# ViT tower kernel: hand-over of the last token group, job order inside the attention groups, and start-up order of the attention stage

A Trainium2 kernel in raw Bass, reviewed for correctness before it was run.

## The reference

~~~python
import numpy as np
import jax
import jax.numpy as jnp
def _softmax(x, axis=-1):
    return jax.nn.softmax(x, axis=axis)
def _gelu(x):
    return jax.nn.gelu(x, approximate=True)
def _silu(x):
    return jax.nn.silu(x)
def _sigmoid(x):
    return jax.nn.sigmoid(x)
def _layernorm(x, axis=-1, eps=1e-05):
    m = jnp.mean(x, axis=axis, keepdims=True)
    v = jnp.var(x, axis=axis, keepdims=True)
    return (x - m) / jnp.sqrt(v + eps)
def _scatter_add(tgt, idx, src, axis=0):
    return tgt.at[idx].add(src)
def _segment_sum(src, seg, n):
    return jax.ops.segment_sum(src, seg, n)
kernel_name = 'mk_vit_tower_cls_d1_tok_img768_r4_6aee12'
def setup_inputs(seed: int=0):
    np.random.seed(seed)
    _w = jnp.asarray
    def _rec_inputs():
        import jax
        import jax.numpy as jnp
        _rk = jax.random.key(seed)
        x = -0.000147625 + 0.999875 * jax.random.normal(jax.random.fold_in(_rk, 1), (64, 3, 224, 224), jnp.float32)
        cls_tok = 0.02 * jax.random.normal(jax.random.fold_in(_rk, 5), (1, 1, 192), jnp.float32)
        return (x, cls_tok)
    x, cls_tok = _rec_inputs()
    def _L0_tok_setup():
        import jax, jax.numpy as jnp
        import numpy as np
        EPS = 1e-05
        P = 16
        def _layernorm(x, gamma, beta):
            mu = jnp.mean(x, axis=-1, keepdims=True)
            var = jnp.mean(jnp.square(x - mu), axis=-1, keepdims=True)
            return (x - mu) * jax.lax.rsqrt(var + EPS) * gamma + beta
        key = jax.random.key(seed)
        ks = jax.random.split(key, 9)
        B, C, H, W = (64, 3, 224, 224)
        dim = 192
        patch_dim = C * P * P
        num_patches = (H // P) ** 2
        img = jax.random.normal(ks[0], (B, C, H, W), dtype=jnp.float32)
        ln1_g = jnp.ones((patch_dim,), jnp.float32)
        ln1_b = jnp.zeros((patch_dim,), jnp.float32)
        W_proj = jax.random.normal(ks[1], (patch_dim, dim), jnp.float32) / np.sqrt(patch_dim)
        b_proj = jnp.zeros((dim,), jnp.float32)
        ln2_g = jnp.ones((dim,), jnp.float32)
        ln2_b = jnp.zeros((dim,), jnp.float32)
        pos_embedding = jax.random.normal(ks[2], (1, num_patches + 1, dim), jnp.float32)
        cls_token = jax.random.normal(ks[3], (1, 1, dim), jnp.float32)
        return {'img': img, 'ln1_g': ln1_g, 'ln1_b': ln1_b, 'W_proj': W_proj, 'b_proj': b_proj, 'ln2_g': ln2_g, 'ln2_b': ln2_b, 'pos_embedding': pos_embedding, 'cls_token': cls_token}
    _L0_tok_all = _L0_tok_setup()
    _L0_tok_in = {k: v for k, v in _L0_tok_all.items() if k in ('ln1_g', 'ln1_b', 'W_proj', 'b_proj', 'ln2_g', 'ln2_b', 'pos_embedding', 'cls_token')}
    del _L0_tok_all
    def _L0_attn_setup():
        import jax, jax.numpy as jnp
        import numpy as np
        B, N, DIM = (16, 577, 192)
        HEADS, HEAD_DIM = (12, 64)
        QKV_DIM = HEADS * HEAD_DIM
        MAX_REL = 14
        TABLE_ROWS = 2 * MAX_REL + 2
        def _rel_indices(n, max_rel):
            m = n - 1
            side = int(m ** 0.5)
            r = np.arange(m)
            dv = r[None, :] // side - r[:, None] // side
            dh = r[None, :] % side - r[:, None] % side
            iv = np.clip(dv, -max_rel, max_rel) + max_rel + 1
            ih = np.clip(dh, -max_rel, max_rel) + max_rel + 1
            iv = np.pad(iv, ((1, 0), (1, 0)))
            ih = np.pad(ih, ((1, 0), (1, 0)))
            return (jnp.asarray(iv), jnp.asarray(ih))
        key = jax.random.key(seed)
        ks = jax.random.split(key, 8)
        return {'x': jax.random.normal(ks[0], (B, N, DIM), jnp.float32), 'qkv_w': jax.random.normal(ks[1], (3 * QKV_DIM, DIM), jnp.float32) * 0.02, 'proj_w': jax.random.normal(ks[2], (DIM, QKV_DIM), jnp.float32) * 0.02, 'proj_b': jnp.zeros((DIM,), jnp.float32), 'tab_kv': jax.random.normal(ks[3], (TABLE_ROWS, HEAD_DIM), jnp.float32) * 0.02, 'tab_kh': jax.random.normal(ks[4], (TABLE_ROWS, HEAD_DIM), jnp.float32) * 0.02, 'tab_vv': jax.random.normal(ks[5], (TABLE_ROWS, HEAD_DIM), jnp.float32) * 0.02, 'tab_vh': jax.random.normal(ks[6], (TABLE_ROWS, HEAD_DIM), jnp.float32) * 0.02}
    _L0_attn_all = _L0_attn_setup()
    _L0_attn_in = {k: v for k, v in _L0_attn_all.items() if k in ('qkv_w', 'proj_w', 'proj_b', 'tab_kv', 'tab_kh', 'tab_vv', 'tab_vh')}
    del _L0_attn_all
    def _L0_ffn_setup():
        import jax, jax.numpy as jnp
        import numpy as np
        B, T, C = (4, 512, 192)
        E, K = (8, 2)
        def _mlp(x, wfc, wproj):
            h = jnp.square(jax.nn.relu(x @ wfc))
            return h @ wproj
        key = jax.random.key(seed)
        ks = jax.random.split(key, 6)
        s = 0.02
        return {'x': jax.random.normal(ks[0], (B, T, C), jnp.float32), 'w_fc_sh': jax.random.normal(ks[1], (C, C), jnp.float32) * s, 'w_proj_sh': jax.random.normal(ks[2], (C, C), jnp.float32) * s, 'w1': jax.random.normal(ks[3], (E, C, C), jnp.float32) * s, 'w2': jax.random.normal(ks[4], (E, C, C), jnp.float32) * s, 'router_w': jax.random.normal(ks[5], (E, C), jnp.float32) * s, 'balance_bias': jnp.zeros((E,), jnp.float32)}
    _L0_ffn_all = _L0_ffn_setup()
    _L0_ffn_in = {k: v for k, v in _L0_ffn_all.items() if k in ('w_fc_sh', 'w_proj_sh', 'w1', 'w2', 'router_w', 'balance_bias')}
    del _L0_ffn_all
    return {'x': x, 'cls_tok': cls_tok, 'L0_tok_ln1_g': _L0_tok_in['ln1_g'], 'L0_tok_ln1_b': _L0_tok_in['ln1_b'], 'L0_tok_W_proj': _L0_tok_in['W_proj'], 'L0_tok_b_proj': _L0_tok_in['b_proj'], 'L0_tok_ln2_g': _L0_tok_in['ln2_g'], 'L0_tok_ln2_b': _L0_tok_in['ln2_b'], 'L0_tok_pos_embedding': _L0_tok_in['pos_embedding'], 'L0_tok_cls_token': _L0_tok_in['cls_token'], 'L0_attn_qkv_w': _L0_attn_in['qkv_w'], 'L0_attn_proj_w': _L0_attn_in['proj_w'], 'L0_attn_proj_b': _L0_attn_in['proj_b'], 'L0_attn_tab_kv': _L0_attn_in['tab_kv'], 'L0_attn_tab_kh': _L0_attn_in['tab_kh'], 'L0_attn_tab_vv': _L0_attn_in['tab_vv'], 'L0_attn_tab_vh': _L0_attn_in['tab_vh'], 'L0_ffn_w_fc_sh': _L0_ffn_in['w_fc_sh'], 'L0_ffn_w_proj_sh': _L0_ffn_in['w_proj_sh'], 'L0_ffn_w1': _L0_ffn_in['w1'], 'L0_ffn_w2': _L0_ffn_in['w2'], 'L0_ffn_router_w': _L0_ffn_in['router_w'], 'L0_ffn_balance_bias': _L0_ffn_in['balance_bias']}
def reference(x, cls_tok, L0_tok_ln1_g, L0_tok_ln1_b, L0_tok_W_proj, L0_tok_b_proj, L0_tok_ln2_g, L0_tok_ln2_b, L0_tok_pos_embedding, L0_tok_cls_token, L0_attn_qkv_w, L0_attn_proj_w, L0_attn_proj_b, L0_attn_tab_kv, L0_attn_tab_kh, L0_attn_tab_vv, L0_attn_tab_vh, L0_ffn_w_fc_sh, L0_ffn_w_proj_sh, L0_ffn_w1, L0_ffn_w2, L0_ffn_router_w, L0_ffn_balance_bias):
    import jax
    import jax.numpy as jnp
    def _L0_tok_ref(img, ln1_g, ln1_b, W_proj, b_proj, ln2_g, ln2_b, pos_embedding, cls_token):
        import jax, jax.numpy as jnp
        import numpy as np
        EPS = 1e-05
        P = 16
        def _layernorm(x, gamma, beta):
            mu = jnp.mean(x, axis=-1, keepdims=True)
            var = jnp.mean(jnp.square(x - mu), axis=-1, keepdims=True)
            return (x - mu) * jax.lax.rsqrt(var + EPS) * gamma + beta
        B, C, H, Wd = img.shape
        h, w = (H // P, Wd // P)
        x = img.reshape(B, C, h, P, w, P)
        x = jnp.transpose(x, (0, 2, 4, 3, 5, 1)).reshape(B, h * w, P * P * C)
        x = _layernorm(x, ln1_g, ln1_b)
        x = jnp.einsum('bnp,pd->bnd', x, W_proj) + b_proj
        x = _layernorm(x, ln2_g, ln2_b)
        cls = jnp.broadcast_to(cls_token, (B, 1, cls_token.shape[-1]))
        x = jnp.concatenate([cls, x], axis=1)
        x = x + pos_embedding
        return x
    def _L0_attn_ref(x, qkv_w, proj_w, proj_b, tab_kv, tab_kh, tab_vv, tab_vh):
        import jax, jax.numpy as jnp
        import numpy as np
        B, N, DIM = (16, 577, 192)
        HEADS, HEAD_DIM = (12, 64)
        QKV_DIM = HEADS * HEAD_DIM
        MAX_REL = 14
        TABLE_ROWS = 2 * MAX_REL + 2
        def _rel_indices(n, max_rel):
            m = n - 1
            side = int(m ** 0.5)
            r = np.arange(m)
            dv = r[None, :] // side - r[:, None] // side
            dh = r[None, :] % side - r[:, None] % side
            iv = np.clip(dv, -max_rel, max_rel) + max_rel + 1
            ih = np.clip(dh, -max_rel, max_rel) + max_rel + 1
            iv = np.pad(iv, ((1, 0), (1, 0)))
            ih = np.pad(ih, ((1, 0), (1, 0)))
            return (jnp.asarray(iv), jnp.asarray(ih))
        b, n, _ = x.shape
        scale = HEAD_DIM ** (-0.5)
        qkv = (x @ qkv_w.T).reshape(b, n, 3, HEADS, HEAD_DIM).transpose(2, 0, 3, 1, 4)
        q, k, v = (qkv[0], qkv[1], qkv[2])
        attn = jnp.einsum('bhqd,bhkd->bhqk', q, k) * scale
        iv, ih = _rel_indices(n, MAX_REL)
        r_p_k = tab_kv[iv] + tab_kh[ih]
        attn = attn + jnp.einsum('bhqd,qkd->bhqk', q, r_p_k) * scale
        attn = jax.nn.softmax(attn, axis=-1)
        out = jnp.einsum('bhqk,bhkd->bhqd', attn, v)
        r_p_v = tab_vv[iv] + tab_vh[ih]
        out = out + jnp.einsum('bhqk,qkd->bhqd', attn, r_p_v)
        out = out.transpose(0, 2, 1, 3).reshape(b, n, QKV_DIM)
        return out @ proj_w.T + proj_b
    def _L0_ffn_ref(x, w_fc_sh, w_proj_sh, w1, w2, router_w, balance_bias):
        import jax, jax.numpy as jnp
        import numpy as np
        B, T, C = (4, 512, 192)
        E, K = (8, 2)
        def _mlp(x, wfc, wproj):
            h = jnp.square(jax.nn.relu(x @ wfc))
            return h @ wproj
        Bx, Tx, Cx = x.shape
        shared = _mlp(x, w_fc_sh, w_proj_sh)
        xf = x.reshape(-1, Cx)
        logits = xf.astype(jnp.float32) @ router_w.T
        scores = jax.nn.sigmoid(logits)
        _, idx = jax.lax.top_k(scores + balance_bias, K)
        tw = jnp.take_along_axis(scores, idx, axis=-1)
        tw = tw / (tw.sum(-1, keepdims=True) + 1e-20)
        combine = (jax.nn.one_hot(idx, E, dtype=tw.dtype) * tw[..., None]).sum(1)
        h = jnp.square(jax.nn.relu(jnp.einsum('nc,ech->neh', xf, w1)))
        y = jnp.einsum('neh,ehc->nec', h, w2)
        routed = jnp.einsum('nec,ne->nc', y, combine)
        return shared + routed.reshape(Bx, Tx, Cx)
    h = _L0_tok_ref(x, L0_tok_ln1_g, L0_tok_ln1_b, L0_tok_W_proj, L0_tok_b_proj, L0_tok_ln2_g, L0_tok_ln2_b, L0_tok_pos_embedding, L0_tok_cls_token)
    h = jnp.concatenate([jnp.broadcast_to(cls_tok, (h.shape[0], 1, h.shape[2])), h], axis=1)
    h = h + _L0_attn_ref(_layernorm(h, axis=-1), L0_attn_qkv_w, L0_attn_proj_w, L0_attn_proj_b, L0_attn_tab_kv, L0_attn_tab_kh, L0_attn_tab_vv, L0_attn_tab_vh)
    h = h + _L0_ffn_ref(_layernorm(h, axis=-1), L0_ffn_w_fc_sh, L0_ffn_w_proj_sh, L0_ffn_w1, L0_ffn_w2, L0_ffn_router_w, L0_ffn_balance_bias)
    return h
_drawn_inputs = setup_inputs
def setup_inputs(seed=0):
    import zlib
    import numpy as np
    out = dict(_drawn_inputs(seed))
    spreads = {'L0_tok_ln1_g': (1.0, 0.2),
     'L0_tok_ln1_b': (0.0, 0.1),
     'L0_tok_b_proj': (0.0, 0.1),
     'L0_tok_ln2_g': (1.0, 0.2),
     'L0_tok_ln2_b': (0.0, 0.1),
     'L0_attn_proj_b': (0.0, 0.1),
     'L0_ffn_balance_bias': (0.0, 0.603)}
    factors = {'cls_tok': 8.0,
     'L0_attn_qkv_w': 3.663,
     'L0_attn_proj_w': 3.538,
     'L0_attn_tab_kv': 8.0,
     'L0_attn_tab_kh': 8.0,
     'L0_attn_tab_vv': 8.0,
     'L0_attn_tab_vh': 8.0,
     'L0_ffn_w_fc_sh': 3.439,
     'L0_ffn_w_proj_sh': 3.171,
     'L0_ffn_w1': 4.858,
     'L0_ffn_w2': 4.39,
     'L0_ffn_router_w': 7.017}
    for name, (base, spread) in spreads.items():
        noise = np.random.default_rng([zlib.crc32(name.encode()), seed]).standard_normal(out[name].shape)
        drawn = base * np.exp(spread * noise) if base else spread * noise
        out[name] = jnp.asarray(drawn.astype(out[name].dtype))
    for name, factor in factors.items():
        out[name] = (out[name] * factor).astype(out[name].dtype)
    return out
~~~

## The kernel before

This version passed the check below.

Parts that the change does not touch are left out, as marked.

~~~python
import numpy as np
import concourse.bass as bass
from concourse import mybir
from contextlib import ExitStack
fp32 = mybir.dt.float32
fp32r = mybir.dt.float32r
ALU = mybir.AluOpType
ACT = mybir.ActivationFunctionType
AX = mybir.AxisListType
B, CH, IMG, PATCH = 64, 3, 224, 16
SIDE = IMG // PATCH
NTOK = SIDE * SIDE + 2
DIM = 192
PDIM = PATCH * PATCH * CH
HEADS, HD = 12, 64
PAIRS = HEADS // 2
EXPERTS = 8
EPS = 1e-5
SCALE = HD ** -0.5
GB = 8
GROUPS = B // GB
GT = GB * NTOK
HALF = NTOK // 2
TILES = 2 * GB
PRIMED = 1
# ... lines 26 to 37 left out
class Memory:
    def __init__(self, nc, ctx, stage):
        self.nc, self.ctx, self.stage = nc, ctx, stage
    def sb(self, name, shape, dt=fp32):
        return self.ctx.enter_context(self.nc.sbuf_tensor(f"{self.stage}_{name}", shape, dt))
    def bank(self, name):
        return self.ctx.enter_context(self.nc.psum_tensor(f"{self.stage}_{name}", [128, 512], fp32))
    def sem(self, name):
        return self.ctx.enter_context(self.nc.semaphore(f"{self.stage}_{name}"))
def view(ap, dims, offset=0):
    return bass.AP(tensor=ap.tensor, offset=ap.offset + offset, ap=[list(ap.ap[0])] + [list(d) for d in dims])
def make_identity(pool, nc, ident, sem):
    nc.gpsimd.memset(ident[:, :], 0.0).then_inc(sem, 1)
    pool.wait_ge(sem, 1)
    nc.gpsimd.affine_select(out=ident[:, :], in_=ident[:, :], compare_op=ALU.not_equal, fill=1.0, base=0,
                            pattern=[[-1, 128]], channel_multiplier=1).then_inc(sem, 1)
def tokens_stage(nc, x, cls_tok, ln1_g, ln1_b, w_proj, b_proj, ln2_g, ln2_b, pos, cls_token, hidden0):
    P = GB * SIDE
    KC = PDIM // 128
    XROW = PATCH * IMG
    SLOTS = 3
    POOLED = 6
    with ExitStack() as ctx:
        m = Memory(nc, ctx, "tok")
        pixels = m.sb("pixels", [P, SLOTS, CH, XROW])
        normed = m.sb("normed", [P, 2, PDIM])
        patchT = m.sb("patchT", [128, 2, KC, P])
        w = m.sb("w", [128, 2, CH, DIM])
        g1, b1 = m.sb("g1", [128, 2, CH]), m.sb("b1", [128, 2, CH])
        b1x = m.sb("b1x", [128, KC, P])
        bias = m.sb("bias", [P, DIM])
        g2, b2 = m.sb("g2", [P, DIM]), m.sb("b2", [P, DIM])
        posb = m.sb("posb", [P, SIDE, DIM])
        eps = m.sb("eps", [128, 1])
        stat1, mv1 = m.sb("stat1", [P, SIDE, CH, 6]), m.sb("mv1", [P, SIDE, 2])
        rstd1, shift1 = m.sb("rstd1", [P, SIDE, 1]), m.sb("shift1", [P, SIDE, 1])
        stat2, mv2, rstd2 = m.sb("stat2", [P, SIDE, 6]), m.sb("mv2", [P, SIDE, 2]), m.sb("rstd2", [P, SIDE, 1])
        y = m.sb("y", [P, SIDE, DIM])
        rows = m.sb("rows", [P, 2, SIDE, DIM])
        cls = m.sb("cls", [B, 2, DIM])
        clsp = m.sb("clsp", [B, DIM])
        ident = m.sb("ident", [128, 128])
        t_bank = [[m.bank(f"t{v}{i}") for i in range(2)] for v in range(2)]
        y_bank = [m.bank(f"y{v}") for v in range(2)]
        pixels_in = [m.sem(f"pixels_in{s}") for s in range(SLOTS)]
        channel_in = [m.sem(f"channel_in{c}") for c in range(CH)]
        last_normed, last_scaled, last_made = m.sem("last_normed"), m.sem("last_scaled"), m.sem("last_made")
        consts_in, weights_in, ident_made = m.sem("consts_in"), m.sem("weights_in"), m.sem("ident_made")
        eps_made = m.sem("eps_made")
        bias_full, w_scaled = m.sem("bias_full"), m.sem("w_scaled")
        dve_step, pool_step, passed = m.sem("dve_step"), m.sem("pool_step"), m.sem("passed")
        mv1_made, sd1_made, shift1_made = m.sem("mv1_made"), m.sem("sd1_made"), m.sem("shift1_made")
        mv2_made, sd2_made, y_made = m.sem("mv2_made"), m.sem("sd2_made"), m.sem("y_made")
        normed_made, turned, patchT_made, projected = (m.sem("normed_made"), m.sem("turned"), m.sem("patchT_made"),
                                                       m.sem("projected"))
        rows_normed, rows_made = m.sem("rows_normed"), m.sem("rows_made")
        rows_out = [m.sem(f"rows_out{s}") for s in range(2)]
        b1x_made, cls_made, cls_out, posb_made = m.sem("b1x_made"), m.sem("cls_made"), m.sem("cls_out"), m.sem("posb_made")
        x_rows = x.rearrange("b c (r p) w -> c r b (p w)", p=PATCH)
        hid_rows = hidden0[:, 2:NTOK, :].rearrange("b (r w) d -> r b (w d)", w=SIDE)
        WEIGHTS, CONSTS = 4, 2 + 1 + 3
        with nc.Block() as block:
            @block.sync
            def _(sp):
                for s in (*rows_out, turned, patchT_made, y_made, rows_normed):
                    sp.sem_inc(s, PRIMED)
                def load(g):
                    for c in range(CH):
                        sp.dma_start(pixels[:, g % SLOTS, c, :], x_rows[c, :, g * GB:(g + 1) * GB, :]
                                     ).then_inc(pixels_in[g % SLOTS] if g else channel_in[c], 16)
                def store(g, s):
                    sp.wait_ge(rows_made, g + 1)
                    sp.dma_start(hid_rows[:, g * GB:(g + 1) * GB, :], rows[:, s, :, :]).then_inc(rows_out[s], 16)
                for g in range(SLOTS):
                    load(g)
# ... lines 113 to 119 left out
                for made, count, lo, hi in ((rows_made, GROUPS, 0, POOLED), (last_made, 1, POOLED, SIDE)):
                    sp.wait_ge(made, count)
                    sp.dma_start(hid_rows[:, last * GB:(last + 1) * GB, lo * DIM:hi * DIM], rows[:, s, lo:hi, :]).then_inc(rows_out[s], 16)
                for s in range(2):
                    sp.wait_ge(rows_out[s], 16 * (GROUPS // 2 + s) + PRIMED)
            @block.scalar
            def _(act):
# ... lines 127 to 130 left out
                def normalise(s, wv, t):
                    v = wv % 2
                    if wv >= 2:
                        act.wait_ge(turned, t - 1 + PRIMED)
                    px = view(pixels[:, s, 0, :], [[IMG, CH * PATCH], [1, PATCH]], wv * PATCH)
                    nc.scalar.activation(view(normed[:, v, :], [[PATCH, CH * PATCH], [1, PATCH]]), px, ACT.Identity,
                                         bias=shift1[:, wv, :], scale=rstd1[:, wv, :]).then_inc(normed_made, 1)
                deviation1(1)
                for g in range(GROUPS):
# ... lines 140 to 142 left out
                    for wv in range(SIDE):
                        v, t = wv % 2, g * SIDE + wv
                        if wv + 1 < SIDE:
                            normalise(s, wv + 1, t + 1)
                        act.wait_ge(turned, t + 1 + PRIMED)
                        for i in range(2):
                            ins = nc.scalar.activation(patchT[:, v, 3 * i:3 * i + 3, :],
# ... lines 150 to 157 left out
            def _(pool):
# ... lines 159 to 165 left out
                pool.dma_start(posb[:, :, :], bass.AP(tensor=pos.tensor, offset=pos.offset + DIM,
                                                      ap=[[SIDE * DIM, SIDE], [0, GB], [1, SIDE * DIM]])).then_inc(consts_in, 16)
                for dst, src in ((cls[:, 0, :], cls_tok[0, 0, :]), (cls[:, 1, :], cls_token[0, 0, :]), (clsp[:, :], pos[0, 0, :])):
                    pool.dma_start(dst, bass.AP(tensor=src.tensor, offset=src.offset, ap=[[0, B], [1, DIM]])
                                   ).then_inc(consts_in, 16)
                pool.wait_ge(consts_in, 16 * CONSTS)
                nc.gpsimd.tensor_tensor(cls[:, 1, :], cls[:, 1, :], clsp[:, :], ALU.add).then_inc(cls_made, 1)
                nc.gpsimd.tensor_tensor(posb[:, :, :], posb[:, :, :],
                                        view(b2[:, :], [[0, SIDE], [1, DIM]]), ALU.add).then_inc(posb_made, 1)
# ... lines 175 to 177 left out
                for g in range(GROUPS):
                    s, n = g % 2, SIDE if g + 1 < GROUPS else POOLED
                    pool.wait_ge(rows_normed, g + 1 + PRIMED)
                    nc.gpsimd.tensor_tensor(rows[:, s, 0:n, :], rows[:, s, 0:n, :], view(g2[:, :], [[0, n], [1, DIM]]), ALU.mult
                                            ).then_inc(pool_step, 1)
                    pool.wait_ge(pool_step, g + 1)
                    nc.gpsimd.tensor_tensor(rows[:, s, 0:n, :], rows[:, s, 0:n, :], posb[:, 0:n, :], ALU.add).then_inc(rows_made, 1)
                pool.wait_ge(cls_out, 16)
            @block.vector
            def _(dve):
# ... lines 188 to 222 left out
                PER_GROUP = SIDE + 3
                for g in range(GROUPS):
                    s, more = g % 2, g + 1 < GROUPS
                    st = Steps(dve, dve_step, 2 + g * PER_GROUP)
                    if more:
                        loads = (g + 1) // SLOTS + (1 if (g + 1) % SLOTS else 0)
                        dve.wait_ge(pixels_in[(g + 1) % SLOTS], 16 * CH * loads)
                    dve.wait_ge(rows_normed, g + PRIMED)
                    for wv in range(SIDE + 1):
                        t = g * SIDE + wv - 1
                        if wv:
                            dve.wait_ge(projected, t + 1)
                            nc.vector.tensor_tensor(y[:, wv - 1, :], y_bank[(wv - 1) % 2][0:P, 0:DIM], bias[:, :], ALU.add
                                                    ).then_inc(y_made, 1)
                        if wv < SIDE and more:
                            ins = statistics1((g + 1) % SLOTS, wv)
                            if wv == SIDE - 1:
                                st.did(ins)
                        if wv:
                            dve.wait_ge(y_made, t + 1 + PRIMED)
                            st.did(nc.vector.bn_stats(stat2[:, wv - 1, :], y[:, wv - 1, :]))
                    if more:
                        dve.wait_ge(normed_made, (g + 1) * SIDE)
                        aggregate(st, mv1, stat1, mv1_made)
                    aggregate(st, mv2, stat2, mv2_made)
                    if more:
                        scale_shift1(st, g + 2)
                    dve.wait_ge(sd2_made, g + 1)
                    st.did(nc.vector.reciprocal(rstd2[:, :, :], rstd2[:, :, :]))
                    st.settle()
                    if g >= 2:
                        dve.wait_ge(rows_out[s], 16 * (g // 2) + PRIMED)
                    for wv in range(SIDE):
                        ins = nc.vector.tensor_scalar(rows[:, s, wv, :], y[:, wv, :], mv2[:, wv, 0:1], rstd2[:, wv, :],
                                                      ALU.subtract, ALU.mult)
                        if wv == (SIDE if more else POOLED) - 1:
                            ins.then_inc(rows_normed, 1)
                    if not more:
                        ins.then_inc(last_normed, 1)
                        dve.wait_ge(last_normed, 1)
                        rest = SIDE - POOLED
                        nc.vector.tensor_tensor(rows[:, s, POOLED:, :], rows[:, s, POOLED:, :], view(g2[:, :], [[0, rest], [1, DIM]]),
                                                ALU.mult).then_inc(last_scaled, 1)
                        dve.wait_ge(last_scaled, 1)
                        dve.wait_ge(posb_made, 1)
                        nc.vector.tensor_tensor(rows[:, s, POOLED:, :], rows[:, s, POOLED:, :], posb[:, POOLED:, :], ALU.add
                                                ).then_inc(last_made, 1)
                    assert st.n == (PER_GROUP if more else PER_GROUP - 2), st.n
            @block.tensor
            def _(pe):
                pe.wait_ge(b1x_made, 1)
                for k in range(KC):
                    ins = nc.tensor.matmul(y_bank[0][0:P, 0:DIM], b1x[:, k, :], w[:, k % 2, k // 2, :], start=(k == 0), stop=(k == KC - 1))
                ins.then_inc(bias_full, 1)
                pe.wait_ge(w_scaled, 1)
                pe.wait_ge(ident_made, 2)
                def turn(wv, t, g):
                    v = wv % 2
                    pe.wait_ge(normed_made, t + 1)
                    if wv >= 2:
                        pe.wait_ge(patchT_made, t - 1 + PRIMED)
                    else:
                        pe.wait_ge(patchT_made, g * SIDE + PRIMED)
                    for k in range(KC):
                        ins = nc.tensor.transpose(t_bank[v][k // 3][:, (k % 3) * P:(k % 3 + 1) * P],
                                                  normed[:, v, 128 * k:128 * (k + 1)], ident[0:P, 0:P])
                    ins.then_inc(turned, 1)
                def project(wv, t, g):
                    v = wv % 2
                    pe.wait_ge(patchT_made, t + 1 + PRIMED)
                    if wv >= 2:
                        pe.wait_ge(y_made, t - 1 + PRIMED)
                    else:
                        pe.wait_ge(y_made, g * SIDE + PRIMED)
                    for k in range(KC):
                        ins = nc.tensor.matmul(y_bank[v][0:P, 0:DIM], patchT[:, v, k, :], w[:, k % 2, k // 2, :],
# ... lines 299 to 306 left out
def attention_stage(nc, hidden0, qkv_w, proj_w, proj_b, tab_kv, tab_kh, tab_vv, tab_vh, hidden1):
    ROWS = 30
    EXT = 32
    WIDE = 72
    NG = 30
    CLSG = 15
    HC = 396
    UNIT = TILES
    STEPS = PAIRS * UNIT
    TURN, FIRST, LAST = 8, 16, 16
    VALUES = GB
    STATS, DEVIATION = 40, 72
    RING = 4
    with ExitStack() as ctx:
# ... lines 321 to 365 left out
        QROWS = 3 * HEADS * HD
# ... lines 367 to 380 left out
        ROWBANKS = [[(CLSG, 0)] + [(14 - r, 1 + SIDE * r) for r in range(4)],
# ... lines 382 to 384 left out
        ROWSPAN = [(0, 57), (57, 56), (113, 56), (169, 29)]
        COLBANKS = [range(0, 4), range(4, 8), range(8, 12), range(12, 14)]
        def prep_jobs():
            return [("proj", p) for p in range(PAIRS)] + [("qkv", t) for t in [*range(RAW, QROWS // 128), *range(RAW)]]
        RAW = GT // DIM * 2
# ... lines 390 to 397 left out
        EARLY = 8
        NEXT = PAIRS
        turns = [("turn", NEXT, j) for j in range(TURN)]
        opening = turns + first_jobs(NEXT)
        COST = {"turn": [10] * TURN, "first": [9] * 8 + [8, 8, 8, 5] + [8, 8, 8, 4] + [10] * VALUES,
                "last": [10, 9, 9, 6, 9, 9, 9, 5] + [7] * 8}
        def spread(first, last):
            between = [[] for _ in range(STEPS)]
            for p in range(PAIRS):
                ending, turning = p + 1 == PAIRS, p + 2 == PAIRS and not last
                def t(*js):
                    return [("turn", NEXT, j) for j in js]
                def f(*js):
                    return [("first", p + 1, j) for j in js] if not ending or not last else []
                def l(*js):
                    return [("last", p - 1, j) for j in js] if p or not first else []
                def v(b):
                    if p % 2:
                        return f(FIRST + b)
                    return [("first", p, FIRST + VALUES // 2 + b)] if p or not first else []
                Q, K, R, C = (range(n, n + 4) for n in (0, 4, 8, 12))
                if ending and not last:
                    jobs = f(Q[0]) + t(2) + f(K[0]) + t(3) + f(Q[1]) + t(4) + f(K[1]) + t(5) + f(Q[2]) + t(6) + f(K[2])
                    jobs += t(7) + f(Q[3], K[3]) + l(0) + f(R[0])
                elif p % 2:
                    jobs = f(K[0], Q[0], K[1], Q[1], Q[2], K[2], Q[3]) + l(0) + f(R[0], K[3])
                else:
                    jobs = v(0) + f(Q[0]) + v(1) + f(Q[1], Q[2]) + v(2) + f(Q[3]) + l(0) + f(R[0]) + v(3)
                def k(a):
                    return v(a) if p % 2 else f(K[a])
                jobs += l(1) + f(R[1]) + k(0) + l(2) + f(R[2]) + l(3) + f(R[3]) + k(1)
                jobs += l(4) + f(C[0]) + k(2) + l(5) + f(C[1]) + l(6) + k(3) + f(C[2]) + l(7, 8) + f(C[3])
                jobs += l(9, 10, 11, 12) + (t(0) if turning else []) + l(13, 14) + (t(1) if turning else []) + l(15)
                begin = 5 if ending and last else 0
                costs = [COST[kind][j] for kind, _, j in jobs]
                for k, job in enumerate(jobs):
                    between[p * UNIT + begin + sum(costs[:k]) * (UNIT - begin) // sum(costs)].append(job)
            return between
        spreads = {"first": spread(True, False), "middle": spread(False, False), "last": spread(False, True)}
        closing = last_jobs(PAIRS - 1)
        flat = {v: [j for js in b for j in js] for v, b in spreads.items()}
        flat["opening"] = opening
        flat["last"] = flat["last"] + closing
        before = {"first": "opening", "middle": "middle", "last": "middle"}
        order = {v: {job: k for k, job in enumerate(jobs)} for v, jobs in flat.items()}
        for v, prev in before.items():
            for (kind, p, j), k in list(order[prev].items()):
                order[v].setdefault((kind, p - PAIRS, j), k - len(flat[prev]))
        OPEN, FIRST_JOBS, G_JOBS = (len(flat[v]) // RING for v in ("opening", "first", "middle"))
        def base_of(g, v):
# ... lines 448 to 457 left out
        with nc.Block() as block:
            @block.sync
            def _(sp):
# ... lines 461 to 479 left out
                def store(g, s, v):
                    for bank in range(RING):
                        if v:
                            sp.wait_ge(free[bank], through(base_of(g + 1, v), v, "last", -1, LAST - 1, bank) + PRIMED)
                        else:
                            sp.wait_ge(free[bank], through(base_of(g, "last"), "last", "last", PAIRS - 1, LAST - 1, bank) + PRIMED)
                    sp.dma_start(h1_tiles[:, bass.ds(g * TILES, TILES), :], xres[:, s, :, :]).then_inc(hidden_out, 16)
                with sp.Fori(0, (GROUPS - 2) // 2) as pair:
                    for s in range(2):
                        g = pair * 2 + s
                        store(g, s, "middle")
                        sp.wait_ge(hidden_out, g * 16 + 16 + PRIMED)
                        sp.dma_start(xres[:, s, :, :], h0_tiles[:, bass.ds((g + 2) * TILES, TILES), :]).then_inc(hid_in[s], 16)
                store(GROUPS - 2, 0, "last")
                store(GROUPS - 1, 1, None)
                sp.wait_ge(hidden_out, 16 * GROUPS + PRIMED)
            @block.gpsimd
            def _(pool):
                make_identity(pool, nc, ident, onehot_made)
                W = 1 + 15 * SIDE
                nc.gpsimd.memset(onehot[:, :], 0.0)
                nc.gpsimd.memset(rowhot, 1.0).then_inc(onehot_made, 1)
                cols = onehot[:, 1:W].rearrange("p (r c) -> p r c", c=SIDE)
                for n, (dst, pattern, base, mult, op, fill) in enumerate((
                        (cols, [[0, 15], [1, SIDE]], 16, -1, ALU.not_equal, 1.0),
                        (onehot[:, 0:1], [[0, 1]], -15, 1, ALU.not_equal, 1.0),
                        (onehot[:, 0:1], [[0, 1]], -30, 1, ALU.not_equal, 1.0),
                        (rowhot, [[1, W]], -1, -SIDE, ALU.is_ge, 0.0),
                        (rowhot, [[-1, W]], SIDE, SIDE, ALU.is_ge, 0.0))):
                    pool.wait_ge(onehot_made, 3 + n)
                    nc.gpsimd.affine_select(out=dst, in_=dst, compare_op=op, fill=fill, base=base, pattern=pattern,
                                            channel_multiplier=mult).then_inc(onehot_made, 1)
                pool.wait_ge(onehot_made, 8)
                nc.gpsimd.tensor_tensor(onehot[:, :], onehot[:, :], rowhot, ALU.add).then_inc(onehot_made, 1)
                for half in range(2):
                    for i, tab in enumerate((tab_kv, tab_kh)):
                        with nc.allow_non_contiguous_dma(reason="a small table, transposed"):
                            pool.dma_start(tabT[64 * half:64 * half + 64, i, :], tab.rearrange("r d -> d r")).then_inc(consts_in, 16)
                pool.dma_start(pbias[:, :], bass.AP(tensor=proj_b.tensor, offset=proj_b.offset, ap=[[0, HALF], [1, DIM]])
                               ).then_inc(consts_in, 16)
                nc.gpsimd.memset(kx[:], 0.0).then_inc(keys_cleared, 1)
                nc.gpsimd.memset(qx[:], 0.0)
                pool.wait_ge(prep_full, PAIRS)
                nc.gpsimd.memset(rx[:], 0.0).then_inc(zeroed, 1)
                pool.wait_ge(zeroed, 1)
                pool.wait_ge(keys_cleared, 1)
                for s in range(2):
                    for lo, head in ((64, 0), (32, 1)):
                        pool.wait_ge(keys_made, 2 * s + head)
                        nc.gpsimd.tensor_copy(view(kx[lo:lo + 32, s, head, :], [[NTOK, GB], [1, NTOK]]),
                                              view(onehot[:, :], [[0, GB], [1, NTOK]])).then_inc(keys_made, 1)
                pool.wait_ge(consts_in, 16 * 5)
                def group(g, s):
                    for i in range(STEPS):
                        pool.wait_ge(inverted, g * STEPS + i + 1)
                        nc.gpsimd.tensor_tensor(prob[:, i % 2, :, :], prob[:, i % 2, :, :],
                                                view(total[:, i % 2, :], [[1, 2], [0, NTOK]]), ALU.mult).then_inc(probs, 1)
                        if i < TILES:
                            if i == 0:
                                pool.wait_ge(norm_made, (g + 1) * TURN)
                            ins = nc.gpsimd.tensor_tensor(xres[:, s, i, :], xres[:, s, i, :], pbias[:, :], ALU.add)
                            if i == TILES - 1:
                                ins.then_inc(resid_made, 1)
                with pool.Fori(0, GROUPS // 2) as pair:
                    for s in range(2):
                        group(pair * 2 + s, s)
            @block.scalar
            def _(act):
# ... lines 548 to 557 left out
                def prep(n):
                    kind, t = prep_jobs()[n]
                    act.wait_ge(prep_full, n + 1)
                    bank, at = prep_bank[n % 4], (t // 6, t % 6)
                    if kind == "qkv":
# ... lines 563 to 568 left out
                def deviation():
                    nc.scalar.activation(sd[:, :, :], mv[:, :, 1:2], ACT.Sqrt, bias=eps[0:HALF, :]).then_inc(sd_made, 1)
                def job(base, g, v, kind, p, j):
                    k, s = order[v][kind, p, j], p % 2
                    if kind == "last" or (kind == "first" and 12 <= j < 16):
# ... lines 574 to 632 left out
                for j in range(TURN):
                    job(0, 0, "opening", *opening[j])
                    for n in (EARLY + 2 * j, EARLY + 2 * j + 1):
                        prep(n)
                act.wait_ge(keys_made, 4)
                for j in opening[TURN:]:
                    job(0, 0, "opening", *j)
# ... lines 640 to 643 left out
            def _(dve):
# ... lines 645 to 647 left out
                PER_GROUP = TILES + 1
# ... lines 649 to 657 left out
                def prep(n):
                    kind, t = prep_jobs()[n]
                    if kind != "qkv":
                        return
                    dve.wait_ge(prep_high, n - PAIRS + 1)
                    bank, at = prep_bank[n % 4], (t // 6, t % 6)
                    nc.vector.tensor_tensor(w0l[:, *at, :], bank[:, 0:128], w0h[:, *at, :].bitcast(fp32), ALU.subtract)
# ... lines 665 to 673 left out
                def begin_turns(g, s, st):
# ... lines 675 to 677 left out
                    for j in range(2):
                        normalise(s, j)
                def job(base, g, gs, v, kind, p, j):
                    k, s = order[v][kind, p, j], p % 2
                    bank, up_to = p_bank[k % RING], base + k // RING + 1
                    if kind == "turn":
                        cols = slice(j * NTOK, (j + 1) * NTOK)
                        dve.wait_ge(high_made, (g + 1) * TURN + j + 1)
                        nc.vector.tensor_tensor(x0l[:, cols], bank[:, 0:NTOK], x0h[:, cols].bitcast(fp32), ALU.subtract)
                        nc.vector.tensor_tensor(x1[C1:128, cols], bank[0:C1, NTOK:2 * NTOK], x1[0:C1, cols].bitcast(fp32),
# ... lines 688 to 691 left out
                    if kind == "first" and 12 <= j < 16:
                        span = COLBANKS[j - 12]
                        n = len(span)
                        if j == 12:
                            for b in range(RING):
                                dve.wait_ge(free[b], through(base, v, kind, p, 11, b) + PRIMED)
                        dve.wait_ge(full[k % RING], up_to)
                        for src, lo, head in ((32, 64, 0), (0, 32, 1)):
# ... lines 700 to 709 left out
                    elif kind == "last" and j < 8:
                        span = COLBANKS[j - 4]
                        n = len(span)
                        if j == 4:
                            for b in range(RING):
                                dve.wait_ge(free[b], through(base, v, kind, p, 3, b) + PRIMED)
                        dve.wait_ge(full[k % RING], up_to)
                        dst = view(oT[:, s, :], [[NTOK, GB], [SIDE, SIDE], [1, n]], 1 + span[0])
                        ins = nc.vector.tensor_tensor(
                            dst, by_image_cols(bank[:, :], n), dst, ALU.add)
                    elif kind == "last":
                        if p == 0:
                            dve.wait_ge(resid_made, g + 1)
                        elif j == 8:
                            for b in range(RING):
                                dve.wait_ge(free[b], through(base, v, kind, p - 1, LAST - 1, b) + PRIMED)
                        dve.wait_ge(full[k % RING], up_to)
                        dst = xres[:, gs if p >= 0 else 1 - gs, 2 * (j - 8):2 * (j - 7), :]
# ... lines 728 to 775 left out
                for n in range(EARLY):
                    prep(n)
                dve.wait_ge(onehot_made, 9)
                begin_turns(0, 0, st)
                STARTED = st.n
# ... lines 781 to 799 left out
                for h in range(2):
                    dve.wait_ge(prep_full, 1 + h + len(prep_jobs()))
                    for s in range(2):
                        ins = nc.vector.tensor_copy(view(vx[:, h:h + 1, s, 64:96], [[4 * 160, GB], [1, EXT]]),
# ... lines 804 to 816 left out
            def _(pe):
                pe.wait_ge(onehot_made, 2)
                def prep(n):
                    kind, t = prep_jobs()[n]
# ... lines 821 to 830 left out
                    else:
                        cols = slice(128 * t, 128 * t + 128)
                        nc.tensor.transpose(bank[:, 0:128], raw_p0[:, cols], ident[:, :])
                        ins = nc.tensor.transpose(bank[:, 128:DIM], raw_p1[:, cols], ident[0:C1, 0:C1])
                    ins.then_inc(prep_full, 1)
                def spread_onehot():
                    pe.wait_ge(onehot_made, 9)
                    for b in range(4):
                        pe.wait_ge(prep_free[b], len(prep_jobs()) // 4)
                    for h in range(2):
                        nc.tensor.transpose(s_bank[h][0:HALF, 0:EXT], onehot[:, h * HALF:(h + 1) * HALF], ident[0:EXT, 0:EXT]
                                            ).then_inc(prep_full, 1)
                def all_read(base, v, kind, p, j, banks=range(RING)):
                    for b in banks:
                        pe.wait_ge(free[b], through(base, v, kind, p, j, b) + PRIMED)
                def job(base, g, v, kind, p, j):
                    k, s, weights = order[v][kind, p, j], p % 2, p % PAIRS
                    bank = p_bank[k % RING]
                    other = [b for b in range(RING) if b != k % RING]
                    if kind == "turn":
                        pe.wait_ge(norm_made, (g + 1) * TURN + j + 1)
                    if kind == "first" and j < 4 and p == NEXT:
                        all_read(base, v, "turn", p, 2 * j + 1, other)
# ... lines 854 to 857 left out
                    if kind == "last" and j == 8:
                        all_read(base, v, "last", p, 7, other)
                    pe.wait_ge(free[k % RING], base + k // RING + PRIMED)
                    if kind == "turn":
                        for t in range(2):
# ... lines 863 to 917 left out
                def weigh(n, i, base, v):
# ... lines 919 to 921 left out
                    if j >= 0 and p % 2 == 0 and head == 0:
                        k = order[v]["first", p, FIRST + b]
                        pe.wait_ge(free[k % RING], through(base, v, "first", p, FIRST + b, k % RING) + PRIMED)
                    pe.wait_ge(probT_made, n - 3 + 1)
                    if not isinstance(n, int) or n >= 4:
# ... lines 927 to 932 left out
                def group(g, s, v):
                    base = base_of(g, v)
                    for i in range(STEPS):
# ... lines 936 to 939 left out
                        K = 128 if head else 96
                        if v != "first" or i >= 2:
                            pe.wait_ge(exps, n - 1)
                        for h in range(2):
                            q0 = b * NTOK + h * HALF
                            ins = nc.tensor.matmul(s_bank[i % 2][0:HALF, h * NTOK:(h + 1) * NTOK],
                                                   qx[0:K, p % 2, head, q0:q0 + HALF],
                                                   kx[0:K, p % 2, head, b * NTOK:(b + 1) * NTOK], start=True, stop=True)
                        ins.then_inc(scores, 1)
                        if v != "first" or i >= 2:
                            turn_probs(n, i)
                        if v != "first" or i >= 3:
                            weigh(n, i, base, v)
                        for j in spreads[v][i]:
                            job(base, g, v, *j)
                for n in range(EARLY):
                    prep(n)
                for j in range(TURN):
                    job(0, -1, "opening", *opening[j])
                    for n in (EARLY + 2 * j, EARLY + 2 * j + 1):
                        prep(n)
                spread_onehot()
                pe.wait_ge(tables_made, 1)
                pe.wait_ge(keys_made, 4)
                pe.wait_ge(zeroed, 1)
                pe.wait_ge(tables_in, 16 * 16)
                for j in opening[TURN:]:
                    job(0, -1, "opening", *j)
                groups(pe, group)
                for i in range(STEPS, STEPS + 3):
                    n = (GROUPS - 1) * STEPS + i
                    if i < STEPS + 2:
                        turn_probs(n, i)
                    weigh(n, i, base_of(GROUPS - 1, "last"), "last")
                for j in closing:
                    job(base_of(GROUPS - 1, "last"), GROUPS - 1, "last", *j)
def experts_stage(nc, hidden1, w_fc_sh, w_proj_sh, w1, w2, router_w, balance_bias, out):
    TB = 3
    BT = TB * 128
    BLOCKS = B * NTOK // BT
    MLPS = EXPERTS + 1
    HID = MLPS * DIM
    HT = (HID + 127) // 128
    with ExitStack() as ctx:
# ... lines 984 to 1022 left out
        gate_rows = nc.dram_tensor("gate_rows", [2, EXPERTS, BT], fp32, kind="Internal").ap()
        h_tiles = hidden1.rearrange("b n d -> (b n) d").rearrange("(t p) d -> p t d", p=128)
        o_tiles = out.rearrange("b n d -> (b n) d").rearrange("(t p) d -> p t d", p=128)
        CHUNKS = [12, 13] + list(range(12))
        SHARED = 2
        GATED = HT - SHARED
        ROUTE, PARTS, GATES, STATS, NORM, TURNS = 3, range(4, 8), 10, 8, 10, 12
        AHEAD = 3
        WEIGHTS = 4
        PIECES = [(EXPERTS * DIM, HID + EXPERTS)] + [(2 * i * DIM, 2 * (i + 1) * DIM) for i in range(EXPERTS // 2)]
        with nc.Block() as block:
            @block.sync
            def _(sp):
# ... lines 1036 to 1058 left out
                for i in range(EXPERTS // 2):
                    for dst, lo, hi in ((raw0, 0, C0), (raw1, C0, DIM)):
                        sp.dma_start(dst[:, 2 * i * DIM:2 * (i + 1) * DIM].rearrange("c (e h) -> c e h", e=2),
                                     w1[2 * i:2 * i + 2, lo:hi, :].rearrange("e c h -> c e h")).then_inc(piece_in[1 + i], 16)
                load(1, 1)
                sp.dma_start(down[:, 0:12, :], w2.rearrange("e h d -> (e h) d").rearrange("(j q) d -> q j d", q=128)
# ... lines 1065 to 1074 left out
                with sp.Fori(0, (BLOCKS - 1) // 2) as pair:
                    for s in range(2):
                        it = pair * 2 + s
                        sp.wait_ge(norm_made, it + 2)
                        load((it + 3) % BLOCKS, 1 - s)
                        sp.wait_ge(acc_out[1 - s], pair * 16 + s * 16 + PRIMED)
                        load_residual(it + 1, 1 - s)
                        spread_gates(it + 1, 1 - s)
# ... lines 1083 to 1085 left out
                sp.wait_ge(hid_in[1], 16 * (BLOCKS // 2 + 1))
                sp.wait_ge(acc_out[0], 16 * (BLOCKS // 2 + 1) + PRIMED)
                sp.wait_ge(acc_out[1], 16 * (BLOCKS // 2) + PRIMED)
            @block.gpsimd
            def _(pool):
                nc.gpsimd.memset(odds[:, :], 0.0).then_inc(odds_cleared, 1)
                nc.gpsimd.memset(down[:, 13, :], 0.0).then_inc(down_cleared, 1)
                nc.gpsimd.memset(hidden[:, :, 13, :], 0.0).then_inc(down_cleared, 1)
                with nc.allow_non_contiguous_dma(reason="a small weight, transposed"):
                    pool.dma_start(raw0[:, HID:], router_w[:, 0:C0].rearrange("e c -> c e")).then_inc(router_in, 16)
# ... lines 1096 to 1168 left out
            def _(dve):
# ... lines 1170 to 1258 left out
                K_BODY = first_steps.n - 2
# ... lines 1260 to 1360 left out
def vit_tower(nc, x, cls_tok, ln1_g, ln1_b, w_proj, b_proj, ln2_g, ln2_b, pos, cls_token, qkv_w, proj_w, proj_b,
              tab_kv, tab_kh, tab_vv, tab_vh, w_fc_sh, w_proj_sh, w1, w2, router_w, balance_bias, out):
    hidden0 = nc.dram_tensor("hidden0", [B, NTOK, DIM], fp32, kind="Internal").ap()
    hidden1 = nc.dram_tensor("hidden1", [B, NTOK, DIM], fp32, kind="Internal").ap()
# ... lines 1365 to 1367 left out
_INS = ['x', 'cls_tok', 'L0_tok_ln1_g', 'L0_tok_ln1_b', 'L0_tok_W_proj', 'L0_tok_b_proj', 'L0_tok_ln2_g',
# ... lines 1369 to 1371 left out
def kernel(**inputs):
# ... lines 1373 to 1376 left out
    for name in _INS:
        a = np.ascontiguousarray(inputs[name])
        arrays[f"in_{name}"] = a
        args.append(nc.dram_tensor(f"in_{name}", a.shape, mybir.dt.from_np(a.dtype), kind="ExternalInput").ap())
    args.append(nc.dram_tensor("out_hidden", (B, NTOK, DIM), fp32, kind="ExternalOutput").ap())
# ... lines 1382 to 1385 left out
~~~

## The change

The change shortens the start-up and the ends of the pipeline. In the token stage the last group's scaling is split five columns to GPSIMD and nine to the Vector engine, both released by one semaphore. In the attention stage two more of the next group's eight turns move into the fifth head pair, so the sixth pair carries a lighter load. GPSIMD prepares the key one-hots before it issues the table loads, and TensorE starts the opening query and key projections before the tables are ready.

~~~diff
--- before.py
+++ after.py
@@ -55,9 +55,9 @@
     P = GB * SIDE
     KC = PDIM // 128
     XROW = PATCH * IMG
     SLOTS = 3
-    POOLED = 6
+    POOLED = 5
     with ExitStack() as ctx:
         m = Memory(nc, ctx, "tok")
         pixels = m.sb("pixels", [P, SLOTS, CH, XROW])
         normed = m.sb("normed", [P, 2, PDIM])
@@ -80,9 +80,9 @@
         t_bank = [[m.bank(f"t{v}{i}") for i in range(2)] for v in range(2)]
         y_bank = [m.bank(f"y{v}") for v in range(2)]
         pixels_in = [m.sem(f"pixels_in{s}") for s in range(SLOTS)]
         channel_in = [m.sem(f"channel_in{c}") for c in range(CH)]
-        last_normed, last_scaled, last_made = m.sem("last_normed"), m.sem("last_scaled"), m.sem("last_made")
+        last_scaled, last_made = m.sem("last_scaled"), m.sem("last_made")
         consts_in, weights_in, ident_made = m.sem("consts_in"), m.sem("weights_in"), m.sem("ident_made")
         eps_made = m.sem("eps_made")
         bias_full, w_scaled = m.sem("bias_full"), m.sem("w_scaled")
         dve_step, pool_step, passed = m.sem("dve_step"), m.sem("pool_step"), m.sem("passed")
@@ -254,13 +254,11 @@
                         dve.wait_ge(rows_out[s], 16 * (g // 2) + PRIMED)
                     for wv in range(SIDE):
                         ins = nc.vector.tensor_scalar(rows[:, s, wv, :], y[:, wv, :], mv2[:, wv, 0:1], rstd2[:, wv, :],
                                                       ALU.subtract, ALU.mult)
-                        if wv == (SIDE if more else POOLED) - 1:
-                            ins.then_inc(rows_normed, 1)
+                    ins.then_inc(rows_normed, 1)
                     if not more:
-                        ins.then_inc(last_normed, 1)
-                        dve.wait_ge(last_normed, 1)
+                        dve.wait_ge(rows_normed, GROUPS + PRIMED)
                         rest = SIDE - POOLED
                         nc.vector.tensor_tensor(rows[:, s, POOLED:, :], rows[:, s, POOLED:, :], view(g2[:, :], [[0, rest], [1, DIM]]),
                                                 ALU.mult).then_inc(last_scaled, 1)
                         dve.wait_ge(last_scaled, 1)
@@ -416,19 +414,20 @@
                         return f(FIRST + b)
                     return [("first", p, FIRST + VALUES // 2 + b)] if p or not first else []
                 Q, K, R, C = (range(n, n + 4) for n in (0, 4, 8, 12))
                 if ending and not last:
-                    jobs = f(Q[0]) + t(2) + f(K[0]) + t(3) + f(Q[1]) + t(4) + f(K[1]) + t(5) + f(Q[2]) + t(6) + f(K[2])
-                    jobs += t(7) + f(Q[3], K[3]) + l(0) + f(R[0])
+                    jobs = f(Q[0]) + t(4) + f(K[0]) + t(5) + f(Q[1]) + t(6) + f(K[1]) + t(7) + f(Q[2], K[2], Q[3], K[3])
+                    jobs += l(0) + f(R[0])
                 elif p % 2:
                     jobs = f(K[0], Q[0], K[1], Q[1], Q[2], K[2], Q[3]) + l(0) + f(R[0], K[3])
                 else:
                     jobs = v(0) + f(Q[0]) + v(1) + f(Q[1], Q[2]) + v(2) + f(Q[3]) + l(0) + f(R[0]) + v(3)
                 def k(a):
                     return v(a) if p % 2 else f(K[a])
                 jobs += l(1) + f(R[1]) + k(0) + l(2) + f(R[2]) + l(3) + f(R[3]) + k(1)
-                jobs += l(4) + f(C[0]) + k(2) + l(5) + f(C[1]) + l(6) + k(3) + f(C[2]) + l(7, 8) + f(C[3])
-                jobs += l(9, 10, 11, 12) + (t(0) if turning else []) + l(13, 14) + (t(1) if turning else []) + l(15)
+                jobs += l(4) + f(C[0]) + l(5) + k(2) + f(C[1]) + l(6, 7) + k(3) + f(C[2], C[3])
+                for j in range(8, 16):
+                    jobs += l(j) + (t((j - 9) // 2) if turning and j % 2 else [])
                 begin = 5 if ending and last else 0
                 costs = [COST[kind][j] for kind, _, j in jobs]
                 for k, job in enumerate(jobs):
                     between[p * UNIT + begin + sum(costs[:k]) * (UNIT - begin) // sum(costs)].append(job)
@@ -510,25 +509,25 @@
                     nc.gpsimd.affine_select(out=dst, in_=dst, compare_op=op, fill=fill, base=base, pattern=pattern,
                                             channel_multiplier=mult).then_inc(onehot_made, 1)
                 pool.wait_ge(onehot_made, 8)
                 nc.gpsimd.tensor_tensor(onehot[:, :], onehot[:, :], rowhot, ALU.add).then_inc(onehot_made, 1)
+                nc.gpsimd.memset(kx[:], 0.0).then_inc(keys_cleared, 1)
+                nc.gpsimd.memset(qx[:], 0.0).then_inc(keys_cleared, 1)
+                pool.wait_ge(onehot_made, 9)
+                pool.wait_ge(keys_cleared, 2)
+                for s in range(2):
+                    for lo, head in ((64, 0), (32, 1)):
+                        pool.wait_ge(keys_made, 2 * s + head)
+                        nc.gpsimd.tensor_copy(view(kx[lo:lo + 32, s, head, :], [[NTOK, GB], [1, NTOK]]),
+                                              view(onehot[:, :], [[0, GB], [1, NTOK]])).then_inc(keys_made, 1)
+                pool.wait_ge(prep_full, PAIRS)
+                nc.gpsimd.memset(rx[:], 0.0).then_inc(zeroed, 1)
                 for half in range(2):
                     for i, tab in enumerate((tab_kv, tab_kh)):
                         with nc.allow_non_contiguous_dma(reason="a small table, transposed"):
                             pool.dma_start(tabT[64 * half:64 * half + 64, i, :], tab.rearrange("r d -> d r")).then_inc(consts_in, 16)
                 pool.dma_start(pbias[:, :], bass.AP(tensor=proj_b.tensor, offset=proj_b.offset, ap=[[0, HALF], [1, DIM]])
                                ).then_inc(consts_in, 16)
-                nc.gpsimd.memset(kx[:], 0.0).then_inc(keys_cleared, 1)
-                nc.gpsimd.memset(qx[:], 0.0)
-                pool.wait_ge(prep_full, PAIRS)
-                nc.gpsimd.memset(rx[:], 0.0).then_inc(zeroed, 1)
-                pool.wait_ge(zeroed, 1)
-                pool.wait_ge(keys_cleared, 1)
-                for s in range(2):
-                    for lo, head in ((64, 0), (32, 1)):
-                        pool.wait_ge(keys_made, 2 * s + head)
-                        nc.gpsimd.tensor_copy(view(kx[lo:lo + 32, s, head, :], [[NTOK, GB], [1, NTOK]]),
-                                              view(onehot[:, :], [[0, GB], [1, NTOK]])).then_inc(keys_made, 1)
                 pool.wait_ge(consts_in, 16 * 5)
                 def group(g, s):
                     for i in range(STEPS):
                         pool.wait_ge(inverted, g * STEPS + i + 1)
@@ -958,13 +957,15 @@
                     job(0, -1, "opening", *opening[j])
                     for n in (EARLY + 2 * j, EARLY + 2 * j + 1):
                         prep(n)
                 spread_onehot()
+                for j in opening[TURN:TURN + 8]:
+                    job(0, -1, "opening", *j)
                 pe.wait_ge(tables_made, 1)
                 pe.wait_ge(keys_made, 4)
                 pe.wait_ge(zeroed, 1)
                 pe.wait_ge(tables_in, 16 * 16)
-                for j in opening[TURN:]:
+                for j in opening[TURN + 8:]:
                     job(0, -1, "opening", *j)
                 groups(pe, group)
                 for i in range(STEPS, STEPS + 3):
                     n = (GROUPS - 1) * STEPS + i
~~~

## The check

The check is the build for the chip, then a run in the instruction-level simulator with its race detector on. The run must end, and the outputs must be finite and agree with the reference within bounds. The ways it can end:

A. it passes
B. a data race: two accesses to the same memory (SBUF, PSUM or DRAM) that nothing orders, a PSUM bank conflict among them
C. a semaphore race: a wait that different increments can meet, or an increment or clear that is not ordered with a wait and can change what the wait sees
D. deadlock or hang: instructions wait on each other for ever, whether the build finds the cycle, the simulator stops, or the run times out
E. NaN or inf turns up in an output or on the way
F. wrong values: finite, but they differ from the reference by more than the check allows
G. a read of memory that was never written or still holds another tile's data, or an access out of bounds
H. the build refuses the kernel: no space, an operand or instruction that the hardware rules do not allow, or a check of the builder such as low-precision accumulation
I. the chip stops the program with an error

## The review, before the run

**Token stage, last group.** `rows_normed` now rises after column 13 in every group. It receives 1 from `sp.sem_inc` and 8 from the Vector engine, 9 in all. `dve.wait_ge(rows_normed, GROUPS + PRIMED)` asks for 9, so only the full set meets it. GPSIMD then works on `rows[:, s, 0:5]` and Vector on `rows[:, s, 5:]`, which are disjoint. The two stores use the same `POOLED`. Safe.

**Job counts.** Pair 4 takes t(0..3) and pair 5 takes t(4..7), where the split was 2 and 6. "first" still has 204 jobs and "middle" 224. Both divide by `RING`, so `FIRST_JOBS` and `G_JOBS` are unchanged.

**Turns against readers of the token buffers.** A turn overwrites x0/x1 columns.
- The current group's last readers are pair 5's Q and K and the late value jobs, all in pair 4 before l(8).
- t(0) follows l(9), so TensorE order and `full` cover the overwrite.
- Q[j] of the next group needs turn 2j+1. Q0 comes after t3, Q1 after t5, Q2 and Q3 after t7. K[j] follows Q[j].

**Value slots.** The visible `vx` view suggests no second buffer per batch. A value job for batch b in an odd pair should then follow the weighing of (b, head 1), which TensorE issues at step 2b+4.
- Odd pairs cost 291. v(2) starts at 181, step 9 (needs 8). v(3) starts at 213, step 11 (needs 10).
- Pair 5 costs 331. The four value jobs fall at steps 7, 8, 10 and 12 (need 4, 6, 8, 10).
- Pair 4 also costs 331. v(3) is at step 4, and the previous pair's weighing ends at step 2.

**l jobs.** They remain in order. l(0) in pair 4 stays at step 3, after the last weighing at step 2. With k(3), C2 and C3 between l(7) and l(8), l(7) sits in l(8)'s own bank. The plain `free[k % RING]` wait covers it, and `all_read` covers the other banks. K3 still precedes C3.

**First turn against the normalisation.** t(0) moves from step 77 to 64 + 249·16//331 = 76. `DEVIATION` is 72. The call to `begin_turns` inside a group is not shown. If it came after step 76's jobs, TensorE would wait on `norm_made` for ever. Four steps remain, so this is probably fine.

**GPSIMD start-up.**
- `onehot_made` reaches 2+1+5+1 = 9, and the copies now wait for 9.
- Both memsets increment `keys_cleared`, and the copies wait for 2. `keys_made` 4 therefore implies that qx and kx are cleared, which is what ScalarE's `act.wait_ge(keys_made, 4)` needs.
- `keys_made` no longer implies that rx is zeroed. TensorE still waits on `zeroed` itself before the remaining opening jobs and the groups.
- The `consts_in` loads now come after `prep_full` reaches 6. That needs only the early preps, provided neither ScalarE nor Vector waits on `consts_in` before them. The visible order on both engines puts `EARLY` preps ahead of the opening work.

**Early Q/K on TensorE.**
- `spread_onehot` waits for six `prep_free` per bank, which is all 24 preps, so the weights should be written. This relies on the last weight write carrying that increment, which is not shown.
- Turns are covered by `all_read`. The p_bank ring is already in use beside the prep banks in the opening, so the two sets should be disjoint.
- ScalarE frees the banks after `keys_made` 4, which depends on GPSIMD alone. There is no cycle.
- R and later jobs still wait for tables, keys and `zeroed`. This assumes that `first_jobs` lists Q and K first.

**Shapes and numerics.** No arithmetic or access pattern changes, only which engine handles token column 5 of the last group.

**Least trust:** t(0) at step 76 against the unseen `begin_turns`, then the early Q/K reads of the weights.

A 0.71, B 0.09, C 0.03, D 0.10, E 0.01, F 0.03, G 0.01, H 0.01, I 0.01

Forecast: A

## The result

The version failed with a data race.

~~~text
RaceCondition: Serialization hazard (Pool instruction with Q7 core 0 writing SBUF partitions 32-47 then Pool instruction with Q7 core 2 writing SBUF partitions 32-47): the earlier instruction is Pool instruction #52 and engine Pool is only synchronized with Pool instructions through #51 when the current instruction issues; two Q7 cores both reading, or both writing, the same 16 SBUF partitions at the same time can corrupt data and hang the Pool engine (seen on trn2 hardware). Make the Pool engine wait for the earlier instruction's completion before it issues the current one.
Earlier instruction:
I-2444 :  PL TensorCopy wait:S[att_keys_made]>=3 out=[dt.float32@att_kx_set+207504:[[6336, 32], [1, 1584]]] in=[dt.float32@att_onehot_set:[[211, 32], [0, 8], [1, 198]]]  update:S[att_keys_made]++1
Current instruction:
I-2446 :  PL Memset wait:S[att_prep_full]>=6 out=[dt.float32@att_rx_set:[[3168, 96], [1, 3168]]] mode=Const constant=0  update:S[att_zeroed]++1
~~~

## The repair

A later version passed the same check. Against the failing version:

~~~diff
--- before.py
+++ after.py
@@ -513,18 +513,19 @@
                 nc.gpsimd.memset(kx[:], 0.0).then_inc(keys_cleared, 1)
                 nc.gpsimd.memset(qx[:], 0.0).then_inc(keys_cleared, 1)
                 pool.wait_ge(onehot_made, 9)
                 pool.wait_ge(keys_cleared, 2)
                 for s in range(2):
                     for lo, head in ((64, 0), (32, 1)):
                         pool.wait_ge(keys_made, 2 * s + head)
                         nc.gpsimd.tensor_copy(view(kx[lo:lo + 32, s, head, :], [[NTOK, GB], [1, NTOK]]),
                                               view(onehot[:, :], [[0, GB], [1, NTOK]])).then_inc(keys_made, 1)
+                pool.wait_ge(keys_made, 4)
                 pool.wait_ge(prep_full, PAIRS)
                 nc.gpsimd.memset(rx[:], 0.0).then_inc(zeroed, 1)
                 for half in range(2):
                     for i, tab in enumerate((tab_kv, tab_kh)):
                         with nc.allow_non_contiguous_dma(reason="a small table, transposed"):
                             pool.dma_start(tabT[64 * half:64 * half + 64, i, :], tab.rearrange("r d -> d r")).then_inc(consts_in, 16)
                 pool.dma_start(pbias[:, :], bass.AP(tensor=proj_b.tensor, offset=proj_b.offset, ap=[[0, HALF], [1, DIM]])
                                ).then_inc(consts_in, 16)
                 pool.wait_ge(consts_in, 16 * 5)
~~~

## Why

The fault is on GPSIMD, in the attention stage's start-up, between the last key copy and the clearing of `rx`. After the change the Pool program runs:

- four copies, each behind `pool.wait_ge(keys_made, 2 * s + head)`;
- `pool.wait_ge(prep_full, PAIRS)`;
- `nc.gpsimd.memset(rx[:], 0.0).then_inc(zeroed, 1)`.

The message's earlier instruction is the last of the four copies. It waits for `keys_made` 3, and `2 * s + head` is 3 only for s = 1, head = 1. The output offset agrees: 207504 = 32·6336 + 3·1584, which is partition 32 and the fourth 1584-element slot of a `kx` row. The current instruction is the memset of `rx`.

The copy moves data between partitions. It reads 32 partitions from the start of `onehot` and writes partitions 32 to 63 of `kx`, since `lo` is 32. By the message, Q7 core 0 does the writing to partitions 32-47. The memset covers 96 partitions of `rx` from its start, and there core 2 writes partitions 32-47. Two cores therefore write the same 16 partitions. `kx` and `rx` are different tensors and no bytes need overlap. The objection concerns the cores and partitions, not two writes to the same bytes.

Nothing orders the two. The copy's own wait for 3 proves every Pool instruction up to the third copy complete, which matches "only synchronized with Pool instructions through #51". The fourth copy, #52, raises `keys_made` to 4, but Pool never waits for 4. The wait before the memset is on `prep_full`. The visible increments of that semaphore are on TensorE, and TensorE's own `pe.wait_ge(keys_made, 4)` stands later in its program than the preps that supply the count of 6. So `prep_full` carries no news of the copy. Program order on Pool is not enough: the Trainium skill's GPSIMD Engine Reference says each core goes on to the next instruction when its own share is done.

The earlier version had the memset of `rx` before the copies, with `pool.wait_ge(zeroed, 1)` and `pool.wait_ge(keys_cleared, 1)` between them. That kept the same pair of instructions apart in the other direction. The change reversed the pair and dropped `pool.wait_ge(zeroed, 1)`. It put in no counterpart for the new order.

The repair is one line, `pool.wait_ge(keys_made, 4)`, ahead of the `prep_full` wait. The four copies are the increments of `keys_made` that are printed, and the last reaches 4 only on completion. The memset thus cannot issue until the copy has finished on all its cores. That is a real ordering on the producer's completion and does what the message asks, so it cures the fault rather than hiding it. No other line differs between the failing and the passing version. The `POOLED` split, the job order, the early query and key jobs and the moved table loads are all kept, and they passed the check as they stand.

The evidence does not settle whether the two instructions would have overlapped in time on a given run. That depends on when `prep_full` reaches 6 relative to the last copy.

## On a chip

Yes, it could do harm: the tool message says that two Q7 cores writing the same 16 SBUF partitions at once can corrupt data and hang the Pool engine, and that this was seen on trn2 hardware. The skill's GPSIMD page supports the missing order, since consecutive Pool instructions are no barrier between cores; that these two would overlap in a given run is not shown.

## The review in hindsight

The review reached the right place and looked in one direction only. It wrote: "`keys_made` no longer implies that rx is zeroed. TensorE still waits on `zeroed` itself before the remaining opening jobs and the groups." That checks what the new order means for other engines. It did not ask what orders Pool's copies and Pool's memset between themselves.

The diff showed that nothing did. It removes `pool.wait_ge(zeroed, 1)`, which had stood between memset and copies, and leaves only `pool.wait_ge(prep_full, PAIRS)` between the last copy and the memset. The loop's waits stop at `2 * s + head` = 3, so Pool does not wait for the fourth copy before the memset. The copy's destination `kx[lo:lo + 32, s, head, :]` against its source `onehot[:, :]` showed a partition shift, the sign that a core writes outside its own 16 partitions. The span of `rx` is in lines left out, but the missing wait was visible.

The doubts that it ranked highest, `begin_turns` and the early weight reads, did not trip the check: the repaired version keeps both and passes. B was given 0.09.

## What to carry to other kernels

When GPSIMD instructions are reordered, treat each pair, neighbours or not, as unordered across the cores unless a semaphore wait or an explicit drain covers the completion of the first. This matters most when their outputs start on different partitions, as `kx[lo:lo + 32]` with `lo` 32 and `rx[:]` do here, because a Q7 core can then write partitions that another core serves in a later instruction, even in a different tensor. A chain of waits for 0, 1, 2, 3 proves all but the last instruction complete, so check whether the same engine waits for the final increment before its next instruction on those partitions. When a wait is deleted because its pair was reversed, check what orders the pair in the new direction.
